# A change to a kernel

A Trainium2 kernel in raw Bass. Each change is traced through the code before it is run; then its result is given, and at the end why.

## The inputs

From the reference program:

~~~python
kernel_name = 'mk_gnn_resnorm_d1_gnn_r32_455fe7'
~~~

The reference program's inputs, by name, type and shape:

~~~text
x: float32 [3125, 128]
src: int32 [53125]
dst: int32 [53125]
L0_gnn_W1: float32 [128, 256]
L0_gnn_as1: float32 [4, 64]
L0_gnn_ad1: float32 [4, 64]
L0_gnn_b1: float32 [256]
L0_gnn_s1W: float32 [128, 256]
L0_gnn_s1b: float32 [256]
L0_gnn_W2: float32 [256, 256]
L0_gnn_as2: float32 [4, 64]
L0_gnn_ad2: float32 [4, 64]
L0_gnn_b2: float32 [256]
L0_gnn_s2W: float32 [256, 256]
L0_gnn_s2b: float32 [256]
L0_gnn_W3: float32 [256, 768]
L0_gnn_as3: float32 [6, 128]
L0_gnn_ad3: float32 [6, 128]
L0_gnn_b3: float32 [128]
L0_gnn_s3W: float32 [256, 128]
L0_gnn_s3b: float32 [128]
~~~

## The kernel

This version passes the check below. Parts that the changes do not touch are left out, as marked.

~~~python
# ... lines 1 to 4 stand in the diff
F32 = mybir.dt.float32
I32 = mybir.dt.int32
ALU = mybir.AluOpType
ACT = mybir.ActivationFunctionType
AX = mybir.AxisListType
P = 128
N = 3125
NB = -(-N // P)
NP = NB * P
# ... lines 14 to 20 left out
CUTS = 544
CG = 68
# ... lines 23 to 28 stand in the diff
BLKS = -(-N // NODES)
XP = N // BLKS
TB = 18
ETILES = BLKS * TB
PAIRS_B = TB // 2
TILES_END = 8
# ... lines 35 to 40 stand in the diff
GB = TB // 6
GR = 6 * PW
# ... lines 43 to 46 left out
SUMW = 150
# ... lines 48 to 54 left out
        self.number, self.D, self.H, self.C = number, D, H, C
        self.ND = D // P
        self.HC = H * C
        self.OUT = self.HC if number < 2 else C
        self.ROW = D + H
        self.HT = H * TB
        self.Q = self.ND * H
DENSE = [Dense(0, 128, 4, 64), Dense(1, 256, 4, 64), Dense(2, 256, 6, 128)]
class Layer:
    def __init__(self, number, D, H, C, CT, tiles, before):
        self.number, self.D, self.H, self.C, self.CT, self.tiles = number, D, H, C, CT, tiles
        self.ND = D // P
        self.HC = H * C
        self.OUT = self.HC if number < 2 else C
# ... lines 69 to 71 left out
        self.HT = H * CT
# ... lines 73 to 82 left out
    for number, (D, H, C, CT) in enumerate(((128, 4, 64, 16), (256, 4, 64, 16), (256, 6, 128, 8))):
# ... lines 84 to 87 left out
def wide(ap, axis, shape):
    return ap.unsqueeze(axis).broadcast_to(shape)
def nodes(i):
    return min(NODES, N - i * NODES)
def pairs(i):
    return PAIRS_B if i < BLKS - 1 else TILES_END // 2
def groups(i):
    return -(-pairs(i) // 3)
def before(of, B):
    return sum(of(b % BLKS) for b in range(B))
def general_path(nc, mem, ps, sem, entered, x, src, dst, params, out):
    taken = [0]
    def sb(name, shape, dt=F32):
        size = int(np.prod(shape[1:]))
        a = mem[0:shape[0], taken[0]:taken[0] + size]
        taken[0] += size
        assert taken[0] <= MEM, taken[0]
        if dt is I32:
            a = a.bitcast(I32)
        if len(shape) == 3:
            a = a.rearrange("p (a b) -> p a b", b=shape[2])
        return a
# ... lines 110 to 116 left out
    dm = sb("dm", [6, NP])
# ... lines 118 to 120 left out
    dloc = edges[:, CUTS:2 * CUTS]
# ... lines 122 to 124 left out
    ident = sb("ident", [P, P])
# ... lines 126 to 142 left out
    mask = carve([96, 2, 257])
# ... lines 144 to 146 left out
    mseg = carve([96, P])
    mrun = carve([96, P])
    fsc = mrun
    wT = carve([96, P])
    expo = wT
    wE = carve([P, 2, 96])
# ... lines 153 to 164 left out
    t1 = carve([P, 768])
    xT = carve([P, 2, 256])
# ... lines 167 to 172 left out
    rden = carve([P, NB * 6])
    x0 = carve([P, 2, P])
    red = carve([P, P])
# ... lines 176 to 179 left out
    bias = carve([P, 512])
# ... lines 181 to 188 left out
    def sums(l):
# ... lines 190 to 306 left out
    def bases(eng, l, c, lag=0):
        _, values = nc.values_load_multi_w_load_instructions(
# ... lines 309 to 362 left out
        def link(ins):
            step[0] += 1
            ins.then_inc(sem("cut_step"), 1)
            v.wait_ge(sem("cut_step"), step[0])
# ... lines 367 to 555 left out
                           pattern=[[-1, P]], channel_multiplier=1).then_inc(sem("ident"), 1)
# ... lines 557 to 592 left out
    def general_scalar(act):
# ... lines 594 to 612 left out
        def layers(plan):
            for l in plan:
                s = l.number
                HT = l.HT
# ... lines 617 to 622 left out
                        act.wait_ge(sem("turned"), after("turned", gg + 2))
# ... lines 624 to 631 left out
                        nc.scalar.activation(wT[0:HT, :], expo[0:HT, :], ACT.Exp).then_inc(sem("wT"), 1)
# ... lines 633 to 635 left out
                def window(T, t, at, par, n_chunk):
# ... lines 637 to 650 left out
                    nc.scalar.activation(dm[0:l.H, bass.ds(at, 1)], dm[0:l.H, bass.ds(at, 1)], ACT.Identity,
                                         bias=firstcol[0:l.H, t % 2:t % 2 + 1], scale=facT[0:l.H, par, t:t + 1]).then_inc(sem("window"), 1)
# ... lines 653 to 674 left out
                    act.wait_ge(sem("preact"), after("preact", NB * s + k + 1))
                    act.wait_ge(sem("features"), after("features", NB * s + k + 1 - 2))
                    hold(act, "act")
                    nc.scalar.activation(texp[:, par, 0:l.OUT], tsum[:, par, 0:l.OUT], ACT.Exp).then_inc(sem("elu"), 1)
# ... lines 679 to 686 left out
    def general_tensor(pe):
        entered(pe)
        give(pe, "turned", "turned_used", "summed", "heads_done", "skip_done", "row_scored", "row_turned")
        pe.wait_ge(sem("ident"), 1)
# ... lines 691 to 723 left out
        def layers(plan):
            for l in plan:
# ... lines 726 to 732 left out
                                            ident[:, :]).then_inc(sem("turned"), 1)
                def expand(c, pair, par, g):
# ... lines 735 to 752 left out
                        pe.wait_ge(sem("scored"), n + 1)
# ... lines 754 to 766 left out
                        pe.wait_ge(sem("wT"), n + 1)
# ... lines 768 to 771 left out
                def chunk(c, pair, par, more):
                    for t in range(CT):
                        T = l.tile0 + c * CT + t
                        g = t // GT
                        z = ps[t % 4]
                        pe.wait_ge(sem("weighted"), T + 1)
                        if t == 0:
                            pe.wait_ge(sem("weights"), l.chunk0 + c + 1)
# ... lines 780 to 800 left out
                pe.wait_ge(sem("rden"), 2 * (s + 1))
# ... lines 802 to 828 left out
    def general_vector(v):
        entered(v)
        step = [0]
        def link(ins):
            step[0] += 1
            ins.then_inc(sem("prep_step"), 1)
            v.wait_ge(sem("prep_step"), step[0])
        give(v, "expo_ready", "merged", "scores_out", "scaled", "preact", "features")
        v.memset(t1[0:NP - N, 0:P], 0.0).then_inc(sem("pad_rows_zero"), 1)
        def score_vectors(layers):
            for l in layers:
                o, a = wofs[l.number], aofs[l.number]
                for k in range(2):
                    for d in range(l.ND):
# ... lines 843 to 845 left out
                        v.tensor_reduce(vvec(l)[:, d, k * l.H:(k + 1) * l.H], prod[:, 0:l.HC].rearrange("p (h c) -> p h c", c=l.C),
                                        axis=AX.X, op=ALU.add).then_inc(sem("vectors"), 1)
# ... lines 848 to 903 left out
        def layers(plan):
            for l in plan:
# ... lines 906 to 922 left out
                def score_step(step, c, pair, par):
# ... lines 924 to 932 left out
                                        ps[5][:, 0:HT].rearrange("p (t h) -> p h t", h=H), ALU.add).then_inc(sem("score_sum"), 1)
                        v.wait_ge(sem("score_sum"), n + 1)
                        v.scalar_tensor_tensor(out=scl[:, 0:HT], in0=sc[:, 0:HT], scalar=SLOPE, in1=sc[:, 0:HT],
                                               op0=ALU.mult, op1=ALU.max).then_inc(sem("scored"), 1)
# ... lines 937 to 958 left out
                    elif step == half + 3:
# ... lines 960 to 969 left out
                        v.tensor_reduce(facT[0:H, par, 0:CT], fdg[0:H, 0:HT].rearrange("p (h t) -> p t h", h=H),
                                        axis=AX.X, op=ALU.add).then_inc(sem("head_factor"), 1)
# ... lines 972 to 975 left out
                                        wide(factE[:, bass.ds(c * CT, CT)], 2, [P, CT, H]), ALU.mult).then_inc(sem("weights"), 1)
# ... lines 977 to 980 left out
                        v.wait_ge(sem("weights"), l.chunk0 + c + 1)
# ... lines 982 to 987 left out
                        last.then_inc(sem("weighted"), 1)
# ... lines 989 to 1031 left out
                v.tensor_scalar(r, ps[7][:, 0:NB * H], 1e-16, None, ALU.add).then_inc(sem("rden"), 1)
                v.wait_ge(sem("rden"), 2 * s + 1)
                v.reciprocal(r, r).then_inc(sem("rden"), 1)
                v.wait_ge(sem("rden"), 2 * s + 2)
                def chain(name, per_block):
                    def start(k):
                        done = [0]
                        def dep(ins):
                            done[0] += 1
                            assert done[0] <= per_block
                            ins.then_inc(sem(f"{name}{s}"), 1)
                            v.wait_ge(sem(f"{name}{s}"), per_block * k + done[0])
# ... lines 1044 to 1047 left out
                def combine(k, pair, par):
                    eb = NB * s + k
                    dep = combining(k)
                    v.wait_ge(sem("elu"), after("elu", eb + 1 - 2))
# ... lines 1052 to 1071 left out
                    v.tensor_tensor(t, t, bias[:, 0:l.OUT], ALU.add).then_inc(sem("preact"), 1)
                def activate(k, pair, par):
                    eb = NB * s + k
                    dep = activating(k)
                    v.wait_ge(sem("elu"), after("elu", eb + 1))
# ... lines 1077 to 1094 left out
                else:
# ... lines 1096 to 1100 left out
                    v.reciprocal(scal, scal).then_inc(sem("inverse"), 1)
# ... lines 1102 to 1110 left out
def fast_path(nc, mem, flag, ps, sem, lsem, x, src, dst, params, out):
    at = [0]
    def sb(shape, dt=F32):
        size = int(np.prod(shape[1:]))
        a = mem[0:shape[0], at[0]:at[0] + size]
        at[0] += size
        assert at[0] <= MEM, at[0]
        if dt is I32:
            a = a.bitcast(I32)
        if len(shape) == 3:
            a = a.rearrange("p (a b) -> p a b", b=shape[2])
        return a
    def dram(name, shape, dt=F32):
# ... lines 1124 to 1130 stand in the diff
    Wt = [sb([P, l.ND, l.HC]) for l in DENSE]
    sWt = [sb([P, l.ND, l.OUT]) for l in DENSE]
    bias = [sb([NODES, 2, l.OUT]) for l in DENSE]
    vv = [sb([P, l.ND, 2 * l.H]) for l in DENSE]
    dnode = [sb([NODES, BLKS, 6]) for _ in range(2)]
    sumb = [sb([P, 12 * SUMW]) for _ in range(2)]
    wohb = [sb([P, LEADW + TB * 6 * PW]) for _ in range(2)]
    windows0 = at[0]
# ... lines 1139 to 1160 stand in the diff
    red, ysum = sb([NODES, P]), [sb([NODES, P]) for _ in range(2)]
    stats, moment, rstd = sb([NODES, 6]), [sb([NODES, 2]) for _ in range(2)], [sb([NODES, 3]) for _ in range(2)]
    idI, mI, thrI, pI = sb([P, P], I32), sb([P, 6], I32), sb([P, 1], I32), sb([P, 1], I32)
    colI, negI = sb([P, P], I32), sb([P, PW], I32)
    sI, sF = sb([CR, CR], I32), sb([CR, CR])
# ... lines 1166 to 1168 left out
    cols, colw = sb([CR, 7]), sb([P, 1])
# ... lines 1170 to 1183 left out
    late, room = sb([CR, 1]), sb([P, 1])
    baseF, gap, gaps, total, anyflag = sb([1, ETILES]), sb([1, BLKS * PAIRS_B]), sb([1, 2]), sb([1, 2]), sb([1, 1])
    stage0 = sb([P, 2, 256])
    X = rbuf[2][0:XP, 0:BLKS * 132].rearrange("p (k c) -> p k c", c=132)
    XI = mem[0:XP, windows0:windows0 + BLKS * P].rearrange("p (k c) -> p k c", c=P)
# ... lines 1189 to 1203 stand in the diff
                 "x_scored0", "x_scored1", "x_scored2", "x_scored3", "x_scored4", "src_cast", "indices_made", "firsts", "bases_made", "local_rows", "flags_made", "base_row_kept", "path_known", "mask_rows", "factor_rows", "tables_made")
# ... lines 1205 to 1219 left out
    def scores_of(l):
        return scl[:, 0:l.H * (TB + 2)]
    def placed(B):
        return DENSE[B // BLKS], B % BLKS
    TOTAL = 3 * BLKS
# ... lines 1225 to 1229 left out
    GROUPS0 = [before(groups, B) for B in range(TOTAL + 1)]
# ... lines 1231 to 1243 left out
    def prepare_sp(sp):
# ... lines 1245 to 1250 left out
        sp.dma_start(dst_p[0:LEAD].unsqueeze(0), lead).then_inc(sem("dst_padded"), 16)
        sp.dma_start(src_p[LEAD:LEAD + E].rearrange("(p e) -> p e", e=425), src.rearrange("(p e) -> p e", e=425)).then_inc(sem("src_padded"), 16)
        sp.dma_start(src_p[LEAD + E:PADALL].rearrange("(p e) -> p e", p=P), padS).then_inc(sem("src_padded"), 16)
        for c in range(NCH):
            sp.wait_ge(sem("X_copied"), c + 1)
            sp.wait_ge(sem("dve_made"), dve_count(f"x_scored{c}"))
            sp.dma_start(feats[0].rearrange("(p k) c -> p k c", k=BLKS)[:, c * CB:(c + 1) * CB, :],
                         X[:, c * CB:(c + 1) * CB, :]).then_inc(sem("feats0_out"), 16)
        sp.wait_ge(sem("dve_made"), dve_count("local_rows"))
        sp.dma_start(dloc_d.rearrange("(c r) e -> r c e", r=CR), dlR).then_inc(sem("prep_rows_out"), 16)
        sp.wait_ge(sem("dve_made"), dve_count("mask_rows"))
        sp.dma_start(mask_d.rearrange("(c r) e -> r c e", r=CR), mR).then_inc(sem("prep_rows_out"), 16)
        for l in DENSE[1:]:
            w = params[l.number]
            sp.dma_start(Wt[l.number], w["W"].rearrange("(d p) c -> p d c", p=P)).then_inc(sem(f"score_weights{l.number}"), 16)
# ... lines 1266 to 1275 left out
    def fast_sp(sp):
        def load_mask(B):
            if B >= TOTAL:
# ... lines 1279 to 1286 stand in the diff
            i = B % BLKS
            if B >= 2:
                sp.wait_ge(lsem("windows_built"), B - 1)
            for g in range(GB):
                sp.dma_start(dlb[B % 2][:, g, :], wide(dloc_d[i * TB + 6 * g:i * TB + 6 * g + 6, :], 1, [6, PW, P])).then_inc(lsem(f"locals{B % 2}"), 16)
        def store_row(B):
            l, i = placed(B)
            if l.number < 2:
                nxt = DENSE[l.number + 1]
                sp.wait_ge(lsem("row_scores"), 2 * (B + 1))
                sp.dma_start(feats[l.number + 1][i * NODES:i * NODES + nodes(i), :], rowb[B % 2][0:nodes(i), 0:nxt.ROW]).then_inc(lsem(f"row_stored{B % 2}"), 16)
            else:
                sp.wait_ge(lsem("normalized"), i + 1)
                sp.dma_start(out[i * NODES:i * NODES + nodes(i), :], yb[i % 2][0:nodes(i), :]).then_inc(lsem(f"out{i % 2}"), 16)
        def load_residual(B):
            l, i = placed(B)
            if l.number == 2:
                if i >= 2:
                    sp.wait_ge(lsem("residual_added"), i - 1)
                sp.dma_start(x0[i % 2][0:nodes(i), :], x[i * NODES:i * NODES + nodes(i), :]).then_inc(lsem(f"residual{i % 2}"), 16)
# ... lines 1307 to 1311 left out
        for l in DENSE:
# ... lines 1313 to 1315 left out
            sp.dma_start(sWt[l.number], w["sW"].rearrange("(d p) c -> p d c", p=P)).then_inc(lsem("late_weights"), 16)
# ... lines 1317 to 1319 left out
        for B in range(TOTAL):
# ... lines 1321 to 1362 left out
        pool.wait_ge(sem("dve_made"), dve_count("tile_found"))
# ... lines 1364 to 1366 left out
        pool.wait_ge(sem("dve_made"), dve_count("offsets_made"))
# ... lines 1368 to 1374 left out
        pool.wait_ge(sem("dve_made"), dve_count("indices_made"))
# ... lines 1376 to 1381 left out
        pool.wait_ge(sem("dve_made"), dve_count("tables_made"))
        for B in range(1, TOTAL):
# ... lines 1384 to 1388 left out
    def prepare_act(act):
# ... lines 1390 to 1392 left out
        act.dma_start(Wt[0], w["W"].rearrange("(d p) c -> p d c", p=P)).then_inc(sem("score_weights0"), 16)
# ... lines 1394 to 1401 left out
        for c in range(NCH):
            nc.scalar.activation(X[:, c * CB:(c + 1) * CB, 0:P], XI[:, c * CB:(c + 1) * CB, :], ACT.Copy).then_inc(sem("X_copied"), 1)
        act.wait_ge(sem("pe_prep"), pe_count("bases_spread"))
        nc.scalar.activation(baseB, ps[5][:, 0:ETILES], ACT.Copy).then_inc(sem("baseB_made"), 1)
    def fast_act(act):
        def exponential(B):
            l, i = placed(B)
            act.wait_ge(lsem("exponents"), B + 1)
            HT = 6 * groups(i) * l.H
            nc.scalar.activation(wT[0:HT, :], expo[0:HT, :], ACT.Exp).then_inc(lsem("weights_T"), 1)
        def evacuate(B, p, bases):
# ... lines 1413 to 1421 left out
                o, i_ = sums_of(l, B)[:, :, bass.ds(bases[p] + 1, PW - 1)], z[:, :, :, 1:PW]
# ... lines 1423 to 1429 stand in the diff
            l, i = placed(B)
            if l.number < 2:
                act.wait_ge(lsem("row_turned"), B + 1)
                n = nodes(i)
                nc.scalar.activation(xT[:, :, i * NODES:i * NODES + n], ps[6][:, 0:2 * NODES].rearrange("p (d n) -> p d n", n=NODES)[:, :, 0:n],
# ... lines 1435 to 1448 left out
        act.wait_ge(sem("dve_made"), dve_count("tables_made"))
        for B in range(TOTAL):
# ... lines 1451 to 1455 left out
            _, bases = nc.values_load_multi_w_load_instructions(
# ... lines 1457 to 1480 left out
        pe.wait_ge(sem("dve_made"), dve_count("heads_cast"))
# ... lines 1482 to 1495 left out
        pe.wait_ge(sem("dve_made"), dve_count("starts_found"))
# ... lines 1497 to 1501 left out
        pe.wait_ge(sem("dve_made"), dve_count("x_vectors"))
# ... lines 1503 to 1512 left out
        pe.wait_ge(sem("dve_made"), dve_count("src_cast"))
# ... lines 1514 to 1517 left out
        pe.wait_ge(sem("dve_made"), dve_count("firsts"))
        nc.tensor.matmul(ps[1][0:CR, 16:16 + NCH], lhsT=sF, rhs=dfirst, start=True, stop=True).then_inc(sem("pe_prep"), 1)
        pe.wait_ge(sem("dve_made"), dve_count("bases_made"))
# ... lines 1521 to 1523 left out
        pe.wait_ge(sem("dve_made"), dve_count("local_rows"))
# ... lines 1525 to 1527 left out
        pe.wait_ge(sem("dve_made"), dve_count("base_row_kept"))
        nc.tensor.matmul(ps[5][:, 0:ETILES], lhsT=ones[0:1, :], rhs=baseF, start=True, stop=True).then_inc(sem("pe_prep"), 1)
        pe.wait_ge(sem("dve_made"), dve_count("flags_made"))
        nc.tensor.matmul(ps[6][0:1, 0:2], lhsT=ones[:, 0:1], rhs=flags, start=True, stop=True).then_inc(sem("pe_prep"), 1)
        node_scores(7, BLKS).then_inc(sem("pe_prep"), 1)
        pe.wait_ge(sem("dve_made"), dve_count("factor_rows"))
# ... lines 1534 to 1536 left out
    def fast_pe(pe):
        def spread_windows(B):
# ... lines 1539 to 1546 left out
        def expand(B):
# ... lines 1548 to 1554 left out
        def turn_scores(B):
            l, i = placed(B)
            s, H, HT = scores_of(l), l.H, 6 * groups(i) * l.H
            pe.wait_ge(lsem("scored"), B + 1)
            nc.tensor.matmul(ps[3][0:HT, 32:32 + EXT], lhsT=s[:, 0:HT], rhs=ident[:, P - EXT:P], start=True, stop=True)
            nc.tensor.transpose(ps[3][0:HT, 32 + EXT:32 + EXT + P], s[:, H:H + HT], ident)
            nc.tensor.matmul(ps[3][0:HT, 32 + EXT + P:32 + RUN], lhsT=s[:, 2 * H:2 * H + HT], rhs=ident[:, 0:EXT],
# ... lines 1562 to 1585 stand in the diff
            if p % 3 == 0:
                pe.wait_ge(lsem("weighted"), GROUPS0[B] + p // 3 + 1)
            z_free(pe, B, p)
            for d in range(l.ND):
# ... lines 1590 to 1593 left out
        def heads(B):
            l, i = placed(B)
            s, n = l.number, nodes(i)
            if B == 0:
# ... lines 1598 to 1616 stand in the diff
            if l.number < 2:
                n = nodes(i)
# ... lines 1619 to 1624 left out
        def score_row(B):
            l, i = placed(B)
            if l.number < 2:
                nxt, n = DENSE[l.number + 1], nodes(i)
                pe.wait_ge(lsem("turned_kept"), B + 1)
                for d in range(2):
                    last = nc.tensor.matmul(ps[6][0:n, 256:256 + 2 * nxt.H], lhsT=xT[:, d, i * NODES:i * NODES + n],
                                            rhs=vv[l.number + 1][:, d, :], start=d == 0, stop=d == 1)
                last.then_inc(lsem("row_scored"), 1)
        pe.wait_ge(sem("dve_made"), dve_count("tables_made"))
        for B in range(TOTAL):
# ... lines 1636 to 1642 stand in the diff
                if p == 0 and more and not shift:
                    spread_windows(B + 1)
                aggregate(B, p)
                if p == 8 and i == BLKS - 3:
                    spread_windows(B + 2)
                if more:
                    if p == 1 - shift // 2:
# ... lines 1650 to 1661 stand in the diff
                    elif p == 5:
                        turn_row(B - 1)
                    elif p == 7:
# ... lines 1665 to 1672 left out
    def link(v, ins):
        step[0] += 1
        ins.then_inc(sem("dve_prep"), 1)
        v.wait_ge(sem("dve_prep"), step[0])
# ... lines 1677 to 1686 left out
    def build_windows(v, B, part):
        i = B % BLKS
        if part == 0:
# ... lines 1690 to 1703 stand in the diff
        v.memset(ones, 1.0)
        v.memset(flags, 0.0)
        v.memset(scl, 0.0)
# ... lines 1707 to 1713 stand in the diff
        link(v, v.tensor_scalar(ident, idI, 0.0, None, ALU.is_equal))
        v.wait_ge(sem("heads_in"), 32)
        v.tensor_copy(headF, headI).then_inc(sem("dve_made"), 1)
# ... lines 1717 to 1720 left out
        v.tensor_copy(rowix[0:BLKS + 1, :], cmax[0:BLKS + 1, :]).then_inc(sem("dve_made"), 1)
# ... lines 1722 to 1736 left out
        link(v, v.scalar_tensor_tensor(out=m6, in0=mI, scalar=float(PW - 1), in1=mlow, op0=ALU.is_le, op1=ALU.mult))
# ... lines 1738 to 1741 left out
        v.scalar_tensor_tensor(out=startP[0:BLKS + 1, :], in0=cmax[0:BLKS + 1, :], scalar=float(P), in1=inner[0:BLKS + 1, :],
                               op0=ALU.mult, op1=ALU.add).then_inc(sem("dve_made"), 1)
        v.wait_ge(sem("pe_prep"), pe_count("offsets_spread"))
        v.tensor_scalar(offS, ps[1][0:CR, 0:NCH], cols[:, 0:1], float(EXT), ALU.add, ALU.add)
        v.tensor_scalar(offD, ps[1][0:CR, 0:NCH], cols[:, 0:1], None, ALU.add).then_inc(sem("dve_made"), 1)
        v.tensor_tensor(flags[0:BLKS, 1:2], ps[1][0:BLKS, 8:9], room[0:BLKS, :], ALU.is_gt)
        score_vectors(v, DENSE[0]).then_inc(sem("dve_made"), 1)
        for c in range(NCH):
            v.wait_ge(sem("pe_prep"), pe_count(f"x_scores{c}"))
            v.tensor_copy(X[:, c * CB:(c + 1) * CB, P:P + 4], ps[XBANK[c]][0:XP, 4 * c * CB:4 * (c + 1) * CB].rearrange("p (k c) -> p k c", c=4)).then_inc(sem("dve_made"), 1)
        v.wait_ge(sem("src_rows"), 16 * NCH)
        v.tensor_copy(sRF, sR).then_inc(sem("dve_made"), 1)
        v.wait_ge(sem("pe_prep"), pe_count("src_turned"))
        v.tensor_copy(idx, ps[2][:, 0:ETILES]).then_inc(sem("dve_made"), 1)
        v.wait_ge(sem("dst_rows"), 16 * NCH)
        link(v, v.tensor_copy(dRF, dR))
        own = dRF[:, :, EXT:EXT + P]
        v.tensor_copy(dfirst, dRF[:, :, EXT:EXT + 1].rearrange("p c o -> p (c o)")).then_inc(sem("dve_made"), 1)
# ... lines 1760 to 1763 left out
        v.tensor_scalar(base, base0, late[:, 0:1], None, ALU.mult).then_inc(sem("dve_made"), 1)
        v.wait_ge(sem("dve_made"), dve_count("bases_made"))
        link(v, v.tensor_tensor(lowest, base, cols[:, 1:1 + NCH], ALU.add))
        v.tensor_tensor(dlR, own, wide(lowest, 2, [CR, NCH, P]), ALU.subtract).then_inc(sem("dve_made"), 1)
        v.tensor_reduce(flags[0:CR, 0:1], dR48, axis=AX.XY, op=ALU.max).then_inc(sem("dve_made"), 1)
        v.wait_ge(sem("pe_prep"), pe_count("base_row"))
        v.tensor_copy(baseF, ps[4][0:1, 0:ETILES]).then_inc(sem("dve_made"), 1)
        pair_bases = ps[4][0:1, 0:ETILES].rearrange("p (b t) -> p b t", t=2)[:, :, 0]
        v.tensor_copy(baseI, pair_bases)
        v.wait_ge(sem("dve_made"), dve_count("base_row_kept"))
# ... lines 1774 to 1780 left out
        link(v, v.tensor_reduce(gaps[:, 0:1], gap, axis=AX.X, op=ALU.max))
        v.tensor_scalar(gaps[:, 1:2], gaps[:, 0:1], float(PW - 1), None, ALU.is_gt)
        v.wait_ge(sem("pe_prep"), pe_count("flags_summed"))
        link(v, v.tensor_reduce(total[:, 0:1], ps[6][0:1, 0:2], axis=AX.X, op=ALU.add))
# ... lines 1785 to 1806 stand in the diff
            l, i = placed(B)
            v.wait_ge(lsem("d_windows"), B + 1)
            G = groups(i)
            v.tensor_tensor(bd[:, 0:G * 6 * l.H].rearrange("p (g t h) -> p g t h", t=6, h=l.H),
                            ps[3][0:GR, 0:G * l.H].rearrange("p (g h) -> p g h", h=l.H).unsqueeze(2).broadcast_to([GR, G, 6, l.H]),
                            m6[0:GR, :].unsqueeze(1).unsqueeze(3).broadcast_to([GR, G, 6, l.H]), ALU.mult).then_inc(lsem("d_blocks"), 1)
        def score(B):
            l, i = placed(B)
            T = 6 * groups(i)
            HT = l.H * T
            v.wait_ge(lsem("expanded"), B + 1)
# ... lines 1818 to 1826 stand in the diff
            turned = ps[3][0:HT, 32:32 + RUN]
            v.wait_ge(lsem(f"mask{B % 2}"), 16 * (B // 2 + 1))
# ... lines 1829 to 1871 stand in the diff
            c = sums_of(l, B)[:, :, bass.ds(bases[p], 1)].rearrange("p (d h) o -> p d (h o)", h=l.H)
# ... lines 1873 to 1877 left out
        def dep(name, ins):
            counts[name] = counts.get(name, 0) + 1
            ins.then_inc(lsem(name), 1)
            v.wait_ge(lsem(name), counts[name])
        def combine(B):
            l, i = placed(B)
            s, n = l.number, nodes(i)
# ... lines 1885 to 1905 stand in the diff
            n = nodes(i)
            e, t = ex[0:n, 0:l.OUT], t3[0:n, 0:l.OUT]
            dep("below_zero", v.tensor_scalar(e, e, 1.0, -1.0, ALU.min, ALU.add))
            if l.number < 2:
                if B >= 2:
                    v.wait_ge(lsem(f"row_stored{B % 2}"), 16 * (B // 2))
                v.tensor_tensor(rowb[B % 2][0:n, 0:256], t, e, ALU.max).then_inc(lsem("features"), 1)
            else:
                dep("hidden", v.tensor_tensor(red[0:n, :], t, e, ALU.max))
# ... lines 1915 to 1920 left out
        def normalize(B):
# ... lines 1922 to 1927 left out
            dep("norm_scale", v.reciprocal(r[:, 2:3], r[:, 1:2]))
            if i >= 2:
# ... lines 1930 to 1936 stand in the diff
            more, prior = i < BLKS - 1, i > 0
            if i == 0:
                spread_blocks(B)
                if B == 0:
                    link(v, score_vectors(v, DENSE[1]))
# ... lines 1942 to 1952 stand in the diff
            built, late = B + 2 < TOTAL, i >= BLKS - 2
            shift = 2 if i == BLKS - 2 else 0
            for p in range(pairs(i)):
                if more:
                    if p == 0 and not shift:
                        spread_blocks(B + 1)
                    elif p == 3 - shift:
                        score(B + 1)
# ... lines 1961 to 1975 stand in the diff
                    if p == 2:
                        combine(B - 1)
# ... lines 1978 to 1985 stand in the diff
                    spread_blocks(B + 2)
            add_column(B, pairs(i) - 1, bases)
            if not more:
# ... lines 1989 to 1992 left out
                activate(B)
# ... lines 1994 to 2000 stand in the diff
def build(nc, x, src, dst, params, out):
    ctx = ExitStack()
    with ctx:
        sems = {}
        def sem(name):
            if name not in sems:
                sems[name] = ctx.enter_context(nc.semaphore(name))
            return sems[name]
# ... lines 2009 to 2015 left out
        mem = ctx.enter_context(nc.sbuf_tensor("mem", [P, MEM], F32))
        flag = ctx.enter_context(nc.sbuf_tensor("flag", [1, 1], I32))
        ps = [ctx.enter_context(nc.psum_tensor(f"ps{i}", [P, 512], F32)) for i in range(8)]
# ... lines 2019 to 2027 left out
            eng.wait_ge(sem("dve_made"), known)
# ... lines 2029 to 2037 left out
        def _(sp):
            run(sp, "sync")
        @block.gpsimd
        def _(pool):
            run(pool, "gpsimd")
        @block.scalar
        def _(act):
            run(act, "scalar")
        @block.tensor
        def _(pe):
            run(pe, "tensor")
        @block.vector
        def _(v):
# ... lines 2051 to 2069 left out
~~~

## The check

Each version is built for the chip and then run in the instruction-level simulator with its race detector on. The run must end, and the outputs must be finite and agree with the reference within bounds. A version can fail by a data race, a semaphore race, a deadlock, NaN or inf, wrong values, a read of memory that it has not written, or a refusal by the build. The simulator fills memory that was never written with NaN and refuses most reads of bytes that still belong to an earlier tile.

## Change 1, to the kernel above

~~~diff
--- before.py
+++ after.py
@@ -1,4 +1,5 @@
 from contextlib import ExitStack
+import math
 import numpy as np
 import concourse.bass as bass
 from concourse import mybir
@@ -23,6 +24,7 @@
 NG8 = CUTS // CG
 BIG = 1.0e30
 SLOPE = 0.2
+LN2 = math.log(2.0)
 EPS = 1e-5
 D_OUT = 128
 NODES = 128
@@ -35,6 +37,7 @@
 PW = 21
 EXT = 48
 RUN = 2 * EXT + P
+MW = 2 * (RUN + 1)
 CB = 5
 CR = CB * TB
 NCH = BLKS // CB
@@ -1124,7 +1127,7 @@
         return nc.dram_tensor(name, shape, dt, kind="Internal").ap()
     feats = [dram(f"feats{l.number}", (N, l.ROW)) for l in DENSE]
     dst_p, src_p = dram("dst_p", (PADALL,), I32), dram("src_p", (PADALL,), I32)
-    mask_d = dram("mask_d", (ETILES, RUN + 1))
+    mask_d = dram("mask_d", (ETILES, MW))
     dloc_d = dram("dloc_d", (ETILES, P))
     rbuf = [sb([P, TB * 262]) for _ in range(3)]
     xT = sb([P, 2, N])
@@ -1139,22 +1142,18 @@
     oh = [sb([P, TB, PW]) for _ in range(2)]
     oht = [sb([GR, GB, P]) for _ in range(2)]
     gt = [sb([NODES, TB, PW]) for _ in range(2)]
-    gm = [sb([GR, GB, NODES]) for _ in range(2)]
     dlb = [sb([GR, GB, P]) for _ in range(2)]
-    mask = [sb([6 * TB, RUN + 1]) for _ in range(2)]
+    mask = [sb([6 * TB, MW]) for _ in range(2)]
     assert at[0] - windows0 >= BLKS * P
     idx = sb([P, ETILES], I32)
-    fact, dloc, baseB = sb([P, ETILES]), sb([P, ETILES]), sb([P, ETILES])
-    basew = sb([GR, BLKS * GB])
+    again, dloc, baseB = sb([P, ETILES]), sb([P, ETILES]), sb([P, ETILES])
     baseI = sb([1, BLKS * PAIRS_B], I32)
     ident, iotaF, neg21, ones = sb([P, P]), sb([P, P]), sb([P, PW]), sb([P, P])
     m6, ncol = sb([P, 6]), sb([P, 1])
     bd, sc0, scl = sb([GR, GB * 36]), sb([P, 6 * TB]), sb([P, 6 * (TB + 2)])
-    fsc, mseg, expo, wT = sb([6 * TB, RUN]), sb([6 * TB, RUN]), sb([6 * TB, P]), sb([6 * TB, P])
-    wE = [sb([P, TB * 6]) for _ in range(2)]
-    dm, dd, dsum = sb([GR, GB * 36]), sb([GR, GB * 6]), sb([NODES, 6])
-    rden = [sb([NODES, 6]) for _ in range(2)]
-    t1, t2, t3, ex = sb([NODES, 768]), sb([NODES, 256]), sb([NODES, 256]), sb([NODES, 256])
+    fsc, mseg, expo, wT = (sb([6 * TB, RUN]) for _ in range(4))
+    guarded, share, alpha = (sb([6 * TB, P]) for _ in range(3))
+    t2, t3, ex = sb([NODES, 256]), sb([NODES, 256]), sb([NODES, 256])
     rowb = [sb([NODES, 262]) for _ in range(2)]
     x0 = [sb([NODES, P]) for _ in range(2)]
     yb = [sb([NODES, P]) for _ in range(2)]
@@ -1189,15 +1188,14 @@
     by_chunk = lambda a, w: a.rearrange("p (c e) -> p c e", e=w)
     dR = by_chunk(rbuf[1][0:CR, 0:NCH * RUN].bitcast(I32), RUN)
     dRF = by_chunk(rbuf[1][0:CR, 1120:2240], RUN)
-    mR = by_chunk(rbuf[1][0:CR, 2240:3365], RUN + 1)
-    ne = by_chunk(rbuf[1][0:CR, 3365:4480], RUN - 1)
+    mR = by_chunk(rbuf[1][0:CR, 2240:2240 + NCH * MW], MW)
+    ne = by_chunk(rbuf[2][0:CR, 3300:3300 + NCH * (RUN - 1)], RUN - 1)
     sR = by_chunk(wohb[0][0:CR, LEADW:LEADW + 640].bitcast(I32), P)
     sRF, dlR = by_chunk(wohb[0][0:CR, LEADW + 640:LEADW + 1280], P), by_chunk(wohb[0][0:CR, LEADW + 1280:LEADW + 1920], P)
     eqR, fR, dR48 = (by_chunk(wohb[1][0:CR, LEADW + k * 640:LEADW + (k + 1) * 640], P) for k in range(3))
     stage = [stage0, sumb[1][:, 0:512].rearrange("p (k c) -> p k c", k=2),
              sumb[0][:, 0:1536].rearrange("p (k c) -> p k c", k=2)]
     prod = sumb[1][:, 512:1280]
-    bmul = sumb[1][0:GR, 1280:1730]
     PE_STEPS = ("heads_spread", "columns", "x_turned0", "x_turned1", "offsets_spread", "x_turned2", "x_turned3", "x_turned4", "x_turned5", "x_turned6",
                 "x_scores0", "x_scores1", "x_scores2", "x_scores3", "x_scores4", "src_turned", "pair_firsts", "base_row", "locals_turned", "bases_spread", "flags_summed", "node_scores", "factors_turned")
     DVE_STEPS = ("rows_cast", "heads_cast", "tile_found", "starts_found", "offsets_made", "x_vectors",
@@ -1279,8 +1277,8 @@
                 return
             l, i = placed(B)
             if B >= 2:
-                sp.wait_ge(lsem("exponents"), B - 1)
-            sp.dma_start(mask[B % 2][0:6 * groups(i) * l.H, :], wide(mask_d[i * TB:i * TB + 6 * groups(i), :], 1, [6 * groups(i), l.H, RUN + 1])).then_inc(lsem(f"mask{B % 2}"), 16)
+                sp.wait_ge(lsem("denominators"), B - 1)
+            sp.dma_start(mask[B % 2][0:6 * groups(i) * l.H, :], wide(mask_d[i * TB:i * TB + 6 * groups(i), :], 1, [6 * groups(i), l.H, MW])).then_inc(lsem(f"mask{B % 2}"), 16)
         def load_locals(B):
             if B >= TOTAL:
                 return
@@ -1423,7 +1421,7 @@
             nc.scalar.activation(o.rearrange("p (d h) w -> p d h w", h=l.H), i_, ACT.Copy).then_inc(lsem("evacuated"), 1)
         def elu(B):
             l, i = placed(B)
-            act.wait_ge(lsem("preact"), B + 1)
+            act.wait_ge(lsem("combined"), B + 1)
             n = nodes(i)
             nc.scalar.activation(ex[0:n, 0:l.OUT], t3[0:n, 0:l.OUT], ACT.Exp).then_inc(lsem("elu"), 1)
         def keep_turned(B):
@@ -1562,24 +1560,9 @@
                              start=True, stop=True).then_inc(lsem("scores_turned"), 1)
         def turn_weights(B):
             l, i = placed(B)
-            pe.wait_ge(lsem("weights_T"), B + 1)
+            pe.wait_ge(lsem("alphas"), B + 1)
             HT = 6 * groups(i) * l.H
-            nc.tensor.transpose(ps[4][:, 128:128 + HT], wT[0:HT, :], ident[0:HT, 0:HT]).then_inc(lsem("weights_back"), 1)
-        def window_sums(B):
-            l, i = placed(B)
-            pe.wait_ge(lsem("weights"), B + 1)
-            for g in range(groups(i)):
-                last = nc.tensor.matmul(ps[3][0:GR, 256 + g * 6 * l.H:256 + (g + 1) * 6 * l.H],
-                                        lhsT=oh[B % 2].rearrange("p t w -> p (t w)")[:, g * GR:(g + 1) * GR],
-                                        rhs=wE[B % 2][:, g * 6 * l.H:(g + 1) * 6 * l.H], start=True, stop=True)
-            last.then_inc(lsem("window_weights"), 1)
-        def node_sums(B):
-            l, i = placed(B)
-            pe.wait_ge(lsem("window_totals"), B + 1)
-            for g in range(groups(i)):
-                last = nc.tensor.matmul(ps[4][0:NODES, 256:256 + l.H], lhsT=gm[B % 2][:, g, :], rhs=dd[:, g * l.H:(g + 1) * l.H],
-                                        start=g == 0, stop=g == groups(i) - 1)
-            last.then_inc(lsem("denominators"), 1)
+            nc.tensor.transpose(ps[4][:, 128:128 + HT], alpha[0:HT, :], ident[0:HT, 0:HT]).then_inc(lsem("weights_back"), 1)
         def aggregate(B, p):
             l, i = placed(B)
             z, rows = bank(B, p), rows_of(l, B)
@@ -1598,19 +1581,19 @@
                 pe.wait_ge(lsem("late_weights"), 16 * 9)
                 pe.wait_ge(sem("score_weights0"), 48)
             sums = sums_of(l, B)
+            if B:
+                pe.wait_ge(lsem("combined"), B)
+            o = 0 if s < 2 else 384
+            for d in range(l.ND):
+                nc.tensor.matmul(ps[5][0:n, o:o + l.OUT], lhsT=xT[:, d, i * NODES:i * NODES + n], rhs=sWt[s][:, d, :],
+                                 start=d == 0, stop=s == 2 and d == l.ND - 1)
             pe.wait_ge(lsem("evacuated"), PAIRS0[B + 1])
             pe.wait_ge(lsem("col_added"), added(B + 1, 0))
-            if B:
-                pe.wait_ge(lsem("combined"), B)
             for h in range(l.H):
-                z, o = (ps[5], h * l.C) if s < 2 or h < 3 else (ps[6], (h - 3) * l.C)
+                o = h * l.C if s < 2 else 0
                 for d in range(l.ND):
-                    nc.tensor.matmul(z[0:n, o:o + l.C], lhsT=sums[:, d * l.H + h, 0:n], rhs=Wt[s][:, d, h * l.C:(h + 1) * l.C],
-                                     start=d == 0, stop=d == l.ND - 1)
-            o = 256 if s < 2 else 384
-            for d in range(l.ND):
-                last = nc.tensor.matmul(ps[5][0:n, o:o + l.OUT], lhsT=xT[:, d, i * NODES:i * NODES + n], rhs=sWt[s][:, d, :],
-                                        start=d == 0, stop=d == l.ND - 1)
+                    last = nc.tensor.matmul(ps[5][0:n, o:o + l.C], lhsT=sums[:, d * l.H + h, 0:n], rhs=Wt[s][:, d, h * l.C:(h + 1) * l.C],
+                                            start=s == 2 and h == 0 and d == 0, stop=d == l.ND - 1 and h == l.H - 1)
             last.then_inc(lsem("heads_done"), 1)
         def turn_row(B):
             l, i = placed(B)
@@ -1636,7 +1619,7 @@
             l, i = placed(B)
             more, prior = i < BLKS - 1, i > 0
             if i == 0:
-                for stage_of in (spread_windows, expand, turn_scores, turn_weights, window_sums, node_sums):
+                for stage_of in (spread_windows, expand, turn_scores, turn_weights):
                     stage_of(B)
             shift = 2 if i == BLKS - 2 else 0
             for p in range(pairs(i)):
@@ -1650,12 +1633,8 @@
                         expand(B + 1)
                     elif p == 3 - shift:
                         turn_scores(B + 1)
-                    elif p == 5 - shift:
+                    elif p == 6 - shift:
                         turn_weights(B + 1)
-                    elif p == 6 - shift:
-                        window_sums(B + 1)
-                    elif p == 7 - shift:
-                        node_sums(B + 1)
                 if prior:
                     if p == 2:
                         heads(B - 1)
@@ -1690,14 +1669,13 @@
             v.scalar_tensor_tensor(out=gt[B % 2], in0=wide(baseB[0:NODES, i * TB:(i + 1) * TB], 2, [NODES, TB, PW]), scalar=ncol[0:NODES, :],
                                    in1=wide(neg21[0:NODES, :], 1, [NODES, TB, PW]), op0=ALU.subtract, op1=ALU.is_equal).then_inc(lsem("node_windows"), 1)
         elif part == 1:
+            if B >= 2:
+                v.wait_ge(lsem("weighted"), GROUPS0[B - 1])
             v.tensor_tensor(oh[B % 2], wide(iotaF[:, 0:PW], 1, [P, TB, PW]), wide(dloc[:, i * TB:(i + 1) * TB], 2, [P, TB, PW]),
                             ALU.is_equal).then_inc(lsem("onehots"), 1)
-        elif part == 2:
+        else:
             v.wait_ge(lsem(f"locals{B % 2}"), 16 * GB * (B // 2 + 1))
             v.tensor_scalar(oht[B % 2], dlb[B % 2], colw[0:GR, :], None, ALU.is_equal).then_inc(lsem("windows_built"), 1)
-        else:
-            v.tensor_tensor(gm[B % 2], wide(iotaF[0:GR, 0:NODES], 1, [GR, GB, NODES]), wide(basew[:, i * GB:(i + 1) * GB], 2, [GR, GB, NODES]),
-                            ALU.is_equal).then_inc(lsem("node_onehots"), 1)
     def prepare_dve(v):
         v.memset(padS, 0).then_inc(sem("pads_made"), 1)
         v.memset(lead, -1).then_inc(sem("pads_made"), 1)
@@ -1707,7 +1685,9 @@
         v.memset(wohb[0][:, 0:LEADW], 0.0)
         v.memset(wohb[1][:, 0:LEADW], 0.0)
         v.memset(mR[:, :, 0:1], -BIG)
-        link(v, v.memset(mR[:, :, RUN:RUN + 1], -BIG))
+        v.memset(mR[:, :, RUN:RUN + 1], -BIG)
+        v.memset(mR[:, :, RUN + 1:RUN + 2], 0.0)
+        link(v, v.memset(mR[:, :, MW - 1:MW], 0.0))
         v.wait_ge(sem("iotas"), 6)
         v.tensor_copy(rowF, rowI).then_inc(sem("dve_made"), 1)
         v.tensor_copy(thr, thrI)
@@ -1785,22 +1765,19 @@
         link(v, v.tensor_tensor(total[:, 1:2], total[:, 0:1], gaps[:, 1:2], ALU.add))
         v.tensor_scalar(flag, total[:, 1:2], 0.0, None, ALU.is_gt).then_inc(sem("dve_made"), 1)
         link(v, v.tensor_tensor(ne, dRF[:, :, 0:RUN - 1], dRF[:, :, 1:RUN], ALU.not_equal))
-        v.tensor_scalar(mR[:, :, 1:RUN], ne, -BIG, None, ALU.mult).then_inc(sem("dve_made"), 1)
+        v.tensor_scalar(mR[:, :, 1:RUN], ne, -BIG, None, ALU.mult)
+        v.tensor_scalar(mR[:, :, RUN + 2:MW - 1], ne, -1.0, 1.0, ALU.mult, ALU.add).then_inc(sem("dve_made"), 1)
         link(v, v.tensor_tensor(eqR, sRF, own, ALU.is_equal))
         v.tensor_tensor(fR, eqR, ne[:, :, EXT:EXT + P], ALU.mult).then_inc(sem("dve_made"), 1)
         v.wait_ge(sem("pe_prep"), pe_count("locals_turned"))
         link(v, v.tensor_copy(dloc, ps[3][:, 0:ETILES]))
         v.wait_ge(sem("baseB_made"), 1)
-        link(v, v.tensor_tensor(bmul.rearrange("p (b t) -> p b t", t=6), baseB[0:GR, :].rearrange("p (b t) -> p b t", t=6),
-                                wide(m6[0:GR, :], 1, [GR, BLKS * GB, 6]), ALU.mult))
-        link(v, v.tensor_reduce(basew, bmul.rearrange("p (b t) -> p b t", t=6), axis=AX.X, op=ALU.add))
-        link(v, v.tensor_scalar(basew, basew, colw[0:GR, :], None, ALU.add))
         v.wait_ge(sem("pe_prep"), pe_count("node_scores"))
         n = nodes(BLKS - 1)
         v.tensor_copy(dnode[0][:, 0:BLKS - 1, 0:4], ps[7][0:NODES, 128:124 + 4 * BLKS].rearrange("p (b c) -> p b c", c=4))
         v.tensor_copy(dnode[0][0:n, BLKS - 1, 0:4], ps[7][0:n, 124 + 4 * BLKS:128 + 4 * BLKS])
         v.wait_ge(sem("pe_prep"), pe_count("factors_turned"))
-        v.tensor_scalar(fact, ps[0][:, 0:ETILES], 1.0, None, ALU.add).then_inc(sem("dve_made"), 1)
+        v.tensor_scalar(again, ps[0][:, 0:ETILES], LN2, None, ALU.mult).then_inc(sem("dve_made"), 1)
         v.wait_ge(sem("dve_made"), dve_count("tables_made"))
     def fast_dve(v):
         def spread_blocks(B):
@@ -1818,9 +1795,12 @@
             v.wait_ge(sem(f"rows{B % 3}"), rows_landed(B))
             v.tensor_tensor(sc0[:, 0:HT].rearrange("p (t h) -> p t h", h=l.H), rows_of(l, B)[:, 0:T, l.D:l.ROW],
                             ps[4][:, 0:HT].rearrange("p (t h) -> p t h", h=l.H), ALU.add).then_inc(lsem("score_sum"), 1)
-            v.wait_ge(lsem("score_sum"), B + 1)
-            v.scalar_tensor_tensor(out=scores_of(l)[:, l.H:l.H + HT], in0=sc0[:, 0:HT], scalar=SLOPE, in1=sc0[:, 0:HT],
-                                   op0=ALU.mult, op1=ALU.max).then_inc(lsem("scored"), 1)
+            v.wait_ge(lsem("score_sum"), 2 * B + 1)
+            v.scalar_tensor_tensor(out=sc0[:, 0:HT], in0=sc0[:, 0:HT], scalar=SLOPE, in1=sc0[:, 0:HT],
+                                   op0=ALU.mult, op1=ALU.max).then_inc(lsem("score_sum"), 1)
+            v.wait_ge(lsem("score_sum"), 2 * B + 2)
+            v.tensor_tensor(scores_of(l)[:, l.H:l.H + HT].rearrange("p (t h) -> p t h", h=l.H), sc0[:, 0:HT].rearrange("p (t h) -> p t h", h=l.H),
+                            wide(again[:, i * TB:i * TB + T], 2, [P, T, l.H]), ALU.add).then_inc(lsem("scored"), 1)
         def segment_max(B):
             l, i = placed(B)
             HT = 6 * groups(i) * l.H
@@ -1829,43 +1809,35 @@
             v.wait_ge(lsem("scores_turned"), B + 1)
             v.tensor_tensor_scan(fsc[0:HT, :], mask[B % 2][0:HT, 0:RUN], turned, 0.0, ALU.add, ALU.max).then_inc(lsem("forward"), 1)
             v.wait_ge(lsem("forward"), B + 1)
-            v.tensor_tensor_scan(mseg[0:HT, RUN - 1:EXT - 1:-1], mask[B % 2][0:HT, RUN:EXT:-1], fsc[0:HT, RUN - 1:EXT - 1:-1], 0.0,
+            v.tensor_tensor_scan(mseg[0:HT, ::-1], mask[B % 2][0:HT, RUN:0:-1], fsc[0:HT, ::-1], 0.0,
                                  ALU.add, ALU.max).then_inc(lsem("segmax"), 1)
             v.wait_ge(lsem("segmax"), B + 1)
-            v.tensor_tensor(expo[0:HT, :], turned[:, EXT:EXT + P], mseg[0:HT, EXT:EXT + P], ALU.subtract).then_inc(lsem("exponents"), 1)
-        def weights(B):
-            l, i = placed(B)
-            T = 6 * groups(i)
-            HT = l.H * T
-            v.wait_ge(lsem("weights_back"), B + 1)
-            v.tensor_tensor(wE[B % 2][:, 0:HT].rearrange("p (t h) -> p t h", h=l.H), ps[4][:, 128:128 + HT].rearrange("p (t h) -> p t h", h=l.H),
-                            wide(fact[:, i * TB:i * TB + T], 2, [P, T, l.H]), ALU.mult).then_inc(lsem("weights"), 1)
+            v.tensor_tensor(expo[0:HT, :], turned, mseg[0:HT, :], ALU.subtract).then_inc(lsem("exponents"), 1)
+        def alphas(B):
+            l, i = placed(B)
+            HT = 6 * groups(i) * l.H
+            own = slice(EXT, EXT + P)
+            within = mask[B % 2][0:HT, RUN + 1:MW]
+            v.wait_ge(lsem("weights_T"), B + 1)
+            v.tensor_tensor_scan(fsc[0:HT, :], within[:, 0:RUN], wT[0:HT, :], 0.0, ALU.mult, ALU.add).then_inc(lsem("summed_forward"), 1)
+            v.wait_ge(lsem("summed_forward"), B + 1)
+            v.tensor_tensor_scan(mseg[0:HT, RUN - 1:EXT - 1:-1], within[:, RUN:EXT:-1], fsc[0:HT, RUN - 1:EXT - 1:-1], 0.0,
+                                 ALU.mult, ALU.max).then_inc(lsem("denominators"), 1)
+            v.wait_ge(lsem("denominators"), B + 1)
+            v.tensor_scalar(guarded[0:HT, :], mseg[0:HT, own], 1e-16, None, ALU.add).then_inc(lsem("den_guarded"), 1)
+            v.wait_ge(lsem("den_guarded"), B + 1)
+            v.reciprocal(share[0:HT, :], guarded[0:HT, :]).then_inc(lsem("rden"), 1)
+            v.wait_ge(lsem("rden"), B + 1)
+            v.tensor_tensor(alpha[0:HT, :], wT[0:HT, own], share[0:HT, :], ALU.mult).then_inc(lsem("alphas"), 1)
         def weight_windows(B, g):
             l, i = placed(B)
             if g == 0:
-                v.wait_ge(lsem("weights"), B + 1)
+                v.wait_ge(lsem("weights_back"), B + 1)
                 if B >= 2:
                     v.wait_ge(lsem("summed"), PAIRS0[B - 1])
-            w = wE[B % 2][:, g * 6 * l.H:(g + 1) * 6 * l.H].rearrange("p (t h) -> p t h", h=l.H)
+            w = ps[4][:, 128 + g * 6 * l.H:128 + (g + 1) * 6 * l.H].rearrange("p (t h) -> p t h", h=l.H)
             v.tensor_tensor(woh_of(l, B)[:, 6 * g:6 * g + 6, :, :], oh[B % 2][:, 6 * g:6 * g + 6, :].unsqueeze(2).broadcast_to([P, 6, l.H, PW]),
                             w.unsqueeze(3).broadcast_to([P, 6, l.H, PW]), ALU.mult).then_inc(lsem("weighted"), 1)
-        def window_totals(B):
-            l, i = placed(B)
-            G = groups(i)
-            v.wait_ge(lsem("window_weights"), B + 1)
-            m = dm[:, 0:G * 6 * l.H].rearrange("p (g t h) -> p g t h", t=6, h=l.H)
-            v.tensor_tensor(m, ps[3][0:GR, 256:256 + G * 6 * l.H].rearrange("p (g t h) -> p g t h", t=6, h=l.H),
-                            m6[0:GR, :].unsqueeze(1).unsqueeze(3).broadcast_to([GR, G, 6, l.H]), ALU.mult).then_inc(lsem("own_weights"), 1)
-            v.wait_ge(lsem("own_weights"), B + 1)
-            v.tensor_reduce(dd[:, 0:G * l.H].rearrange("p (g h) -> p g h", h=l.H), m.rearrange("p g t h -> p g h t"), axis=AX.X, op=ALU.add
-                            ).then_inc(lsem("window_totals"), 1)
-        def reciprocals(B):
-            l, i = placed(B)
-            n = nodes(i)
-            v.wait_ge(lsem("denominators"), B + 1)
-            v.tensor_scalar(dsum[0:n, 0:l.H], ps[4][0:n, 256:256 + l.H], 1e-16, None, ALU.add).then_inc(lsem("den_guarded"), 1)
-            v.wait_ge(lsem("den_guarded"), B + 1)
-            v.reciprocal(rden[B % 2][0:n, 0:l.H], dsum[0:n, 0:l.H]).then_inc(lsem("rden"), 1)
         def add_column(B, p, bases):
             l, i = placed(B)
             z = sums_psum(l, bank(B, p))
@@ -1885,21 +1857,12 @@
             v.wait_ge(lsem("heads_done"), B + 1)
             if i == 0:
                 dep("bias_summed", v.tensor_tensor(bias[s][:, 0, :], bias[s][:, 0, :], bias[s][:, 1, :], ALU.add))
-            r = rden[B % 2][0:n, :]
             if s < 2:
-                v.tensor_tensor(t1[0:n, 0:256].rearrange("p (h c) -> p h c", c=l.C), ps[5][0:n, 0:256].rearrange("p (h c) -> p h c", c=l.C),
-                                wide(r[:, 0:4], 2, [n, 4, l.C]), ALU.mult)
-                dep("combined", v.tensor_tensor(t2[0:n, :], ps[5][0:n, 256:512], bias[s][0:n, 0, :], ALU.add))
-                v.tensor_tensor(t3[0:n, :], t1[0:n, 0:256], t2[0:n, :], ALU.add).then_inc(lsem("preact"), 1)
+                dep("combined", v.tensor_tensor(t3[0:n, :], ps[5][0:n, 0:256], bias[s][0:n, 0, :], ALU.add))
             else:
-                for k in range(2):
-                    last = v.tensor_tensor(t1[0:n, k * 384:(k + 1) * 384].rearrange("p (h c) -> p h c", c=l.C),
-                                           ps[5 + k][0:n, 0:384].rearrange("p (h c) -> p h c", c=l.C),
-                                           wide(r[:, 3 * k:3 * k + 3], 2, [n, 3, l.C]), ALU.mult)
-                dep("heads_scaled", last)
-                dep("heads_summed", v.tensor_reduce(red[0:n, :], t1[0:n, :].rearrange("p (h c) -> p c h", c=l.C), axis=AX.X, op=ALU.add))
-                dep("combined", v.scalar_tensor_tensor(out=t2[0:n, 0:P], in0=red[0:n, :], scalar=1.0 / l.H, in1=ps[5][0:n, 384:512], op0=ALU.mult, op1=ALU.add))
-                v.tensor_tensor(t3[0:n, 0:P], t2[0:n, 0:P], bias[s][0:n, 0, :], ALU.add).then_inc(lsem("preact"), 1)
+                dep("heads_scaled", v.scalar_tensor_tensor(out=t2[0:n, 0:P], in0=ps[5][0:n, 0:P], scalar=1.0 / l.H, in1=bias[s][0:n, 0, :],
+                                                           op0=ALU.mult, op1=ALU.add))
+                dep("combined", v.tensor_tensor(t3[0:n, 0:P], ps[5][0:n, 384:512], t2[0:n, 0:P], ALU.add))
         def activate(B):
             l, i = placed(B)
             v.wait_ge(lsem("elu"), B + 1)
@@ -1930,7 +1893,7 @@
                 v.wait_ge(lsem(f"out{i % 2}"), 16 * (i // 2))
             v.tensor_scalar(yb[i % 2][0:n, :], ysum[i % 2][0:n, :], moment[i % 2][0:n, 0:1], r[:, 2:3], ALU.subtract, ALU.mult).then_inc(lsem("normalized"), 1)
         for B in range(2):
-            for part in range(4):
+            for part in range(3):
                 build_windows(v, B, part)
         for B in range(TOTAL):
             l, i = placed(B)
@@ -1942,11 +1905,9 @@
                     score_vectors(v, DENSE[2])
                 score(B)
                 segment_max(B)
-                weights(B)
+                alphas(B)
                 for g in range(GB):
                     weight_windows(B, g)
-                window_totals(B)
-                reciprocals(B)
             _, bases = nc.values_load_multi_w_load_instructions(
                 baseI[0:1, i * PAIRS_B:i * PAIRS_B + pairs(i)], engines=[v.engine], min_val=0, max_val=NODES,
                 skip_runtime_bounds_check_because="clamped when made")
@@ -1961,15 +1922,12 @@
                     elif p == 4 - shift:
                         segment_max(B + 1)
                     elif p == 5 - shift:
-                        weights(B + 1)
+                        alphas(B + 1)
+                    elif p == 6 - shift:
                         weight_windows(B + 1, 0)
-                    elif p == 6 - shift:
+                    elif p == 7 - shift:
                         for g in range(1, groups(i + 1)):
                             weight_windows(B + 1, g)
-                    elif p == 7 - shift:
-                        window_totals(B + 1)
-                    elif p == 8 - shift:
-                        reciprocals(B + 1)
                 if p == 1 and i >= 2:
                     normalize(B - 2)
                 if prior and more:
@@ -1978,8 +1936,8 @@
                     elif p == 3:
                         activate(B - 1)
                 if built and p < 2 and not late:
-                    build_windows(v, B + 2, 2 * p)
-                    build_windows(v, B + 2, 2 * p + 1)
+                    for part in ((0, 1), (2,))[p]:
+                        build_windows(v, B + 2, part)
                 if p > 1:
                     add_column(B, p - 1, bases)
                 if p == 8 and i == BLKS - 3:
@@ -1994,7 +1952,7 @@
                 normalize(B)
                 for later in range(B + 1, B + 3):
                     if later < TOTAL:
-                        for part in range(4):
+                        for part in range(3):
                             build_windows(v, later, part)
     return dve_count("path_known"), {"sync": (prepare_sp, settled_sp, fast_sp), "gpsimd": (prepare_pool, settled_pool, fast_pool), "scalar": (prepare_act, None, fast_act),
             "tensor": (prepare_pe, None, fast_pe), "vector": (prepare_dve, None, fast_dve)}
~~~

### Trace

1. Hunks in order.
 - `math`, `LN2`, and `MW = 2 * (RUN + 1)` = 450. `mask_d` widens to (ETILES, 450).
 - SBUF: `gm`, `basew`, `wE`, `dm`, `dd`, `dsum`, `rden`, `t1` go. `mask` widens, `expo` and `wT` become RUN wide, and `guarded`, `share`, `alpha` are new. `fact` becomes `again`.
 - Staging: `mR` widens in `rbuf[1]`, `ne` moves to `rbuf[2]`, `bmul` goes.
 - SP: `load_mask` waits on `denominators`. ACT: `elu` waits on `combined`.
 - PE: `turn_weights` reads `alpha`. `window_sums` and `node_sums` go. `heads` accumulates onto the skip product in ps[5].
 - DVE: `build_windows` has three parts and `oh` waits on `weighted`. The mask rows gain 0/1 entries, `score` gains an add, and `segment_max` covers the full RUN. `alphas` is new, `weight_windows` reads ps[4], `combine` is shorter, and the schedule shifts.

2. Space. Added floats per partition are mask 450, expo and wT 192, and the three new tiles 384, total 1026. Removed are gm 768, basew 75, wE 216, dm 108, dd 18, dsum 6, rden 12 and t1 768, total 1971. The total shrinks. The assert over `XI` needs 3200: 756 + 768 + 756 + 768 + 900 = 3948, so it holds.

3. Does `XI` now overlap a buffer with an unordered writer? 756 + 768 + 756 + 768 = 3048, so `XI` reaches 152 floats into `mask[0]` and covers `dlb`. SP writes both in `fast_sp`. `prepare_sp` has already waited `sem("X_copied"), c + 1` for every chunk, and `x_scored{c}`, which follows the PE reads. Ordered.

4. Staging bounds. `mR` is 2240 to 2240 + 2250 = 4490, inside 18 * 262 = 4716. `ne` is 3300 to 3300 + 5 * 223 = 4415. `X` ends at 25 * 132 = 3300, so the two only touch. The gather for B = 2 follows `pool.wait_ge(... "tables_made")`, while the last read of `ne` is for `fR`, earlier on DVE. Whether another alias sits in `rbuf[2]` past 3300 is in omitted lines.

5. Are all 450 mask columns written? 0 and 224 get -BIG. 1..223 get ne * -BIG. 225 gets 0. `RUN + 2:MW - 1` is 226..448, 223 columns, matching ne's width. 449 gets 0. The `mask_rows` increment sits on the last write; the preceding product is earlier on the strict-FIFO DVE. The count of `dve_made` is unchanged.

6. Scan indices. The backward max writes `mseg[..., ::-1]`, 224 elements, with mask 224 down to 1 and fsc 223 down to 0. Element j uses mask[j+1], the boundary between j and j+1, so each element gets its segment maximum and expo is at most 0. The forward sum uses within[0..223], where within[0] is 0 and within[j] is 1 - ne[j-1]. The backward pass uses within 224..49 and fsc 223..48, 176 each. Prefix sums of positive numbers never fall, so `mult, max` yields the segment total. The exponents are now needed in the halos too, and the new full-width subtraction and Exp supply them, because `wT[0:HT, :]` is now 224 wide.

7. Can a halo corrupt a sum? The halo for tile t-1 or t+1 comes from `scl` columns of the same block. At block ends these are memset or stale scores, finite, and dst changes at the block's first edge and where its own edges end, so there within is 0. Segments longer than the halo appear to be what `dR48` flags for the other path; its lines are left out. A segment of at most 48 is fully visible from any own edge. Every own segment holds its own maximum, so its sum is at least 1 and the reciprocal is finite.

8. `again`. Formerly the weight was multiplied by 1 + f, where f = eqR * ne is 0 or 1. Adding f * ln 2 before the softmax gives exp(s) * (1 + f). The denominator formerly summed weights including that factor; it does now as well. Equal in value.

9. `score` counts. There are two increments of `score_sum` per B. At B = 0 the waits are 1 and 2, at B = 30 they are 61 and 62, and at B = 74 they are 149 and 150. The in-place STT reads and writes the same elements. `scl` is rewritten only after `segment_max` of the previous block waited on `scores_turned`.

10. Reuse of temporaries. `fsc` is rewritten in `alphas` after `segmax` was waited on. `mseg` is read by the exponent subtraction, and `weights_T` implies `exponents`. `expo` for B+1 is written after `weights_T` B+1 was waited on. ACT rewrites `wT` after `exponents` B+2, later in DVE order than `alphas(B)`. `alpha` is rewritten after `weights_back` B+1, waited on in `weight_windows(B, 0)`. Each true dependency inside `alphas` has its own wait.

11. Mask buffer. `load_mask(B)` waits `denominators >= B - 1`; that increment sits on the last scan reading `mask[B % 2]` of block B-2. Only DVE raises it in the printed code, once per block.

12. ps[4] is now read during `weight_windows`, at p = 6 and 7. Could PE's next `expand` collide? `expand(B+1)` runs at p = 1 of block B, while aggregate has waited only for group 0. Its operand `bd` comes from `spread_blocks(B+1)`, which DVE issues at p = 0 of block B, after all groups of `weight_windows(B)`. The Trainium skill says VectorE's queue is strict FIFO. The `d_blocks` wait in `expand` is in left-out lines, though `bd` requires it. At BLKS-3, `spread_blocks(B+2)` is at p = 8, after p = 7. No collision.

13. ps[3]. `spread_windows` no longer follows a `window_totals` wait. `turn_weights` waits on `alphas`, which follows the read of `turned`. Closed.

14. `oh`. For B = 2 the wait is GROUPS0[1] = 3, reached before block 0's p = 0. At B = 25 it is GROUPS0[24] = 72, all groups of blocks 0 to 23. PE no longer reads `oh`. `gt` was last read by `spread_windows`, covered by `d_windows`; `oht` by `expand`, covered by `expanded`.

15. `heads` in ps[5]. For s < 2 the skip product has start at d = 0 and sets bits in 0:256. The head matmuls have no start, so they accumulate, since the PSUM page in the Trainium skill says a set bit means add. For s = 2 the skip lands in 384:512, and the head group then starts once at h = 0, d = 0. That clears bits in the whole bank but not data, and nothing accumulates onto 384:512 afterwards. Six heads sum in 0:128 and `1.0 / l.H` scales them. The missing stop flags have no observable effect on hardware.

16. Early skip matmuls. They precede the `evacuated` wait. At B = 0, ACT's read of ps[5] for `baseB` precedes `baseB_made`, which DVE waits on before `tables_made`, which PE waits on. Later, `combined >= B` sits on the last ps[5] read. `late_weights` is waited on first. `xT` from layer s-1 was waited on through `turned_kept`.

17. `combine`. Each instruction has at most one PSUM input. `t3` is ready at `combined`, so the new `elu` wait is correct. `t2` is waited on by `heads_scaled`.

18. Deadlock. At p = 5 DVE waits on `weights_T`, less than the old `weights_back`. At p = 6 it waits on `weights_back`, where PE has passed aggregate(B, 6); DVE has by then added columns through 4, one deeper than at the old p = 5. Any rotation of two or more banks proceeds. With shift 2 the stages fall at 1, 2, 3, 4, 5, each distinct. For i = 0 PE runs four stages and DVE the matching ones. ACT's slot for `exponential` is left out, but it already had to precede the old p = 5 step.

19. Weighing. No fault was found in printed lines. The riskiest access is `weight_windows` reading ps[4] next to the next `expand`, closed by `d_blocks` following all groups on DVE. Residual risk lies in omitted aliases and waits, and in the open accumulation flags. The forecast is a pass.

Verdict before the run: it passes the check (chance of passing: 86 in 100).

### Result

The version failed with a data race.

~~~text
RaceCondition: Single-core race (core 0)
WRITE(mem) without proper synchronization with prior op READ(mem) which is DVE instruction #813, but this WRITE is only synchronized with DVE instructions through #812.
Prior Instruction I-43398 : DVE TensorTensor wait:S[branch9]>=176 out=[dt.float32@mem_set+42609:[[53180, 128], [1, 256]]] in=[dt.float32@mem_set+41835:[[53180, 128], [1, 256]], dt.float32@mem_set+42091:[[53180, 128], [1, 256]]] op=AluOpType.max  update:S[branch38]++1
Current Instruction I-43400 : DVE TensorTensor wait:S[branch25]>=25 out=[dt.float32@mem_set+41835:[[53180, 53], [1, 256]]] in=[dt.float32@ps5_set:[[512, 53], [1, 256]], dt.float32@mem_set+23726:[[53180, 53], [1, 256]]] op=AluOpType.add  update:S[branch20]++1
~~~

## Trying a fix

The prior instruction is the max in `activate(23)`, which reads `t3` at 41835 and `ex` at 42091. The current one is the add in `combine(24)`, which writes 53 rows of `t3` at 41835: `nodes(24)` is 3125 - 24 * 128 = 53. Its only wait is `heads_done` at 25; the max raises `features`, which DVE does not await in between. Formerly `combine` wrote `t1` and `t2` first and waited for `combined` before writing `t3`; the change writes `t3` first. In mid-layer the later stages' waits cover the read; the last block likely issues the two calls back to back. Before the write DVE must await `features` at B. Layer 2 needs nothing: its `hidden` and `heads_scaled` are awaited. An `i == 0` block awaits `bias_summed`.

~~~diff
--- before.py
+++ after.py
@@ -1859,4 +1859,6 @@
                 dep("bias_summed", v.tensor_tensor(bias[s][:, 0, :], bias[s][:, 0, :], bias[s][:, 1, :], ALU.add))
             if s < 2:
+                if B:
+                    v.wait_ge(lsem("features"), B)
                 dep("combined", v.tensor_tensor(t3[0:n, :], ps[5][0:n, 0:256], bias[s][0:n, 0, :], ALU.add))
             else:
~~~

`activate(B - 1)` precedes `combine(B)` on DVE and raises `features` to B, so the wait is met without another engine and orders the max before the write. The count holds through B = 49, as both layers raise it once per block. No space changes. The remaining risk is a later fault hidden behind block 24, chiefly layer 2's accumulation in `ps[5]` or a left-out wait. The other reused temporaries have awaited readers, so a pass is likely. Chance of passing: 86 in 100.

The patched version passed the check.

The run confirms that the `features` wait before the write of `t3` is enough; it was not run on a chip. The patch cures the fault, at block 49 as at block 24. At the other blocks later waits on DVE already covered the `max`, so there it adds no order. The change stays whole. The back-to-back order that the try calls likely rests on left-out lines.

## Why change 1 failed

The rule, taken from the message, is that DVE program order alone does not order a write after a read; a DVE wait on an increment attached to the reader or to a later DVE compute instruction does. Before the change the completion wait on the `t2` add gave that. Chip harm is unclear: the Trainium skill measures stale same-engine read after write and says unheld Vector instructions start earlier, which does not settle a write after a read.

The trace in hindsight. Step 17 stopped short: "`t3` is ready at `combined`, so the new `elu` wait is correct." That is true of the readers of the new value, but the step never asked who had last read the old one. Step 10, on reused temporaries, skipped `t3` too.

The printed code leads there. `if prior and more:` excludes block 24 from the spaced `combine(B - 1)` and `activate(B - 1)`. The pair loop prints no other call, so both very likely sit in the four omitted lines under `if not more:`, with `combine(B)` after them and ahead of `activate(B)`. Block 49 has the same shape, and the patched version's wait covers it. Block 74 was already protected by `dep("hidden", ...)` and `dep("heads_scaled", ...)`.

Step 18 followed the DVE schedule only for blocks with a successor.

To carry over. When a change drops an intermediate instruction whose completion was waited on, check every later access on that engine for an earlier access to the same bytes, at least one of the two a write, that this wait also ordered and that no other wait does. Do it at the last block too, where stages normally spaced apart run back to back.
